# A change to a kernel

A Trainium2 kernel in raw Bass. Each change is traced through the code before it is run; then its result is given, and at the end why.

## The inputs

From the reference program:

~~~python
kernel_name = 'mk_seq_postln_d1_jaxref_r4_ed1e14'
~~~

The reference program's inputs, by name, type and shape:

~~~text
L0_attn_x: float32 [8, 512, 256]
L0_attn_Wqkv: float32 [256, 768]
L0_attn_Wout: float32 [256, 256]
L0_ffn_w1_w: float32 [1024, 256]
L0_ffn_w1_s: float32 [1024]
L0_ffn_w2_w: float32 [1024, 256]
L0_ffn_w2_s: float32 [1024]
L0_ffn_h1_w: float32 [1024, 1024]
L0_ffn_h1_s: float32 [1024]
L0_ffn_h2_w: float32 [1024, 1024]
L0_ffn_h2_s: float32 [1024]
L0_ffn_w3_w: float32 [256, 1024]
L0_ffn_w3_s: float32 [256]
~~~

## The kernel

This version passes the check below. Parts that the changes do not touch are left out, as marked.

~~~python
from contextlib import ExitStack
import numpy as np
import concourse.bass as bass
from concourse import mybir
ALU = mybir.AluOpType
ACT = mybir.ActivationFunctionType
AX = mybir.AxisListType
F32 = mybir.dt.float32
F32R = mybir.dt.float32r
U8 = mybir.dt.uint8
P = 128
NB = 8
TB = 512
NT = TB // P
D = 256
KD = D // P
H = 16
HD = D // H
HALF = HD // 2
# ... lines 20 to 24 left out
GH = 4
NG = H // GH
STEPS = NG * NT
SLOT = 64
PARTS = 3 * HD
H8 = H // 2
# ... lines 31 to 49 left out
LAG_NORM, LAG_TURN, LAG_WEIGH = 2, 3, 4
# ... lines 51 to 75 left out
OPENS = (0, 2, 3, 5)
# ... lines 77 to 95 left out
def gelu_order():
    order = {}
    for K in range(-4, TILES * PAIRS):
        p, kappa = divmod(K, TILES)
        for name, kk in raw_gelus(kappa):
            pair = p + 1 if kappa >= 24 else p
            if pair < PAIRS:
                order[pair, name, kk] = len(order)
    return order
GELU_NO = gelu_order()
def att_block(T, step):
    b, r = divmod(T - step, STEPS)
    return b if r == 0 and 0 <= b < NB else None
def split_block(T):
    b = att_block(T, SPLIT_X)
    return 2 if T == SPLIT_2 else b if b is not None and b > 2 else None
def proj_block(T, step):
    if att_block(T + 1, step) == NB - 1:
# ... lines 114 to 119 stand in the diff
    uses = []
    for kind, steps in (("A", QK_A), ("B", QK_B), ("V", V_STEP), ("P", PROJ_STEP), ("N", TURN_STEP)):
        for n, step in enumerate(steps):
            b = (proj_block if kind == "P" else att_block)(T, step)
            if b is not None and (b > 0 or step >= 0) and ((kind, n) in EARLY and (kind, b) != ("P", NB - 1)) == early:
                uses.append((kind, b, n))
    return uses
def misc_order():
    order = []
    for T in range(FFN_AT + 16 * NB):
        order += misc_uses(T, True) + misc_uses(T, False)
    return order
MISC = misc_order()
MISC_NO = {use: n for n, use in enumerate(MISC)}
def glu_unit(m, up):
    return 4 * (m // 2) + 2 * up + m % 2
def unit_of(idx):
    if idx < GLU_UNITS:
        return ("U" if idx % 4 >= 2 else "G"), 2 * (idx // 4) + idx % 2
    return "H", idx - GLU_UNITS
def slot_units(j):
    return 4 * (j + 1) if j < 4 else GLU_UNITS + j - 3
def wait_count(eng, sem, count):
    if count > 0:
        eng.wait_ge(sem, count)
def build(nc, x, xT, wqkv, wout, wffn, wh2, w3, s1, s2, sh1, sh2, s3, cos, sin, lower, upper, bias, ident, out):
    x_v = x.rearrange("(b t p) d -> b p t d", b=NB, t=NT)
    out_v = out.rearrange("(b t p) d -> b p t d", b=NB, t=NT)
    with ExitStack() as ctx:
# ... lines 149 to 153 left out
        x1_d = scratch("x1_d", (NB, P, NT, D))
# ... lines 155 to 159 left out
        def sb(name, shape, dt=F32, at=None):
            size = int(np.prod(shape[1:])) * (1 if dt == U8 else 4)
            if at is None:
                at = cursor[0]
                cursor[0] += (size + 31) // 32 * 32
            return nc.alloc_sbuf_tensor_at(name, shape, dt, offset=at)
        def bank(name):
            return ctx.enter_context(nc.psum_tensor(name, [P, 512], F32))
        def sem(name):
            return ctx.enter_context(nc.semaphore(name))
# ... lines 170 to 203 left out
        v_s = [sb(f"v_s{i}", [P, NT, H, HD, 2]) for i in range(2)]
        merged_s = [sb(f"merged_s{i}", [P, GH, P]) for i in range(2)]
        prob = [sb(f"prob{i}", [P, GH, P]) for i in range(NPROB)]
        probT = [sb(f"probT{j}", [P, GH, 2 * P]) for j in range(NT)]
        low = [sb(f"low{i}", [P, GH]) for i in range(2)]
        total = [sb(f"total{i}", [P, GH]) for i in range(2)]
        inv = [sb(f"inv{i}", [P, GH]) for i in range(2)]
        head_hi = [sb(f"head_hi{i}", [P, TB], F32R) for i in range(2)]
        head_lo = [sb(f"head_lo{i}", [P, TB], F32R) for i in range(2)]
        attT_hi, attT_lo = sb("attT_hi", [P, KD, TB], F32R), sb("attT_lo", [P, KD, TB], F32R)
        wo_hi, wo_lo = sb("wo_hi", [P, KD, D], F32R), sb("wo_lo", [P, KD, D], F32R)
        x_s = sb("x_s", [P, NT, D])
        bias_s = sb("bias_s", [P, P])
        take_s, lower_s, upper_s = (sb(n, [P, P], U8) for n in ("take_s", "lower_s", "upper_s"))
        a_end = cursor[0]
        assert a_end <= nc.sbuf_usable_end, a_end
        cursor[0] = zone_h0
        wq_f = sb("wq_f", [P, KD, 3 * D])
        wo_f = sb("wo_f", [P, KD, D])
# ... lines 223 to 228 stand in the diff
        cursor[0] = zone_q
        op_hi, op_lo = [], []
        def operand_slot(i):
            op_hi.append(sb(f"op_hi{i}", [P, QK, TB], F32R))
            op_lo.append(sb(f"op_lo{i}", [P, QK, TB], F32R))
        for i in range(2):
            operand_slot(i)
        wc_hi_lo, wc_raw = [], []
        for i in range(NW):
            wc_raw.append(sb(f"wc_raw{i}", [P, TB], at=cursor[0] + 4 * TB))
            wc_hi_lo.append(sb(f"wc{i}", [P, 2, TB], F32R))
        w3_hi = sb("w3_hi", [P, KH, D], F32R)
        w3_raw = sb("w3_raw", [P, KH, D], at=cursor[0])
        w3_lo = sb("w3_lo", [P, KH, D], F32R)
        r0, r1, r2, r3, r4 = (sb(f"r{i}", [P, QK, TB]) for i in range(5))
        raw_of = {"B11": r0, "B21": r1, "B12": r2, "B22": r3}
# ... lines 245 to 252 left out
        x1_s = sb("x1_s", [P, NT, D])
        y_s = sb("y_s", [P, NT, D])
# ... lines 255 to 257 left out
        ps_ffn = banks[0:3]
        ps_score = banks[3:5]
        ps_probT, ps_head, ps_misc = banks[5], banks[6], banks[7]
        ps_first = {("A", 0): banks[0], ("B", 0): banks[1], ("A", 1): banks[2], ("B", 1): banks[6],
                    ("V", 0): banks[7], ("V", 1): banks[5]}
        ps_tile = (banks[7], banks[0], banks[1], banks[2])
        ps_y = (banks[3:5], banks[5:7])
        ps_half = (ps_tile[QK - 1], ps_y[0][0])
        N_CONST = 9
        const_in, const_set, zero_set = sem("const_in"), sem("const_set"), sem("zero_set")
        turns_in, x0_in, x0_hi, x0_split = sem("turns_in"), [sem("x00_in"), sem("x01_in")], sem("x0_hi"), sem("x0_split")
        wattn_in = [sem("wq0_in"), sem("wq1_in"), sem("wo_in")]
        wattn_hi, wattn_split = sem("wattn_hi"), sem("wattn_split")
        xT_in, xT_hi_ready, xT_ready = sem("xT_in"), sem("xT_hi_ready"), sem("xT_ready")
        x_in = sem("x_in")
        first_done, misc_done = sem("first_done"), sem("misc_done")
        rope_read, rope_sum, qk_high, qk_low = sem("rope_read"), sem("rope_sum"), sem("qk_high"), sem("qk_low")
# ... lines 275 to 280 stand in the diff
        inv_ready, prob_ready = sem("inv_ready"), sem("prob_ready")
        head_hi_ready, att_in = sem("head_hi_ready"), [sem("att_in0"), sem("att_in1")]
        res_read = sem("res_read")
        stats_ready, mean_ready, rstd_step, rstd_ready = (
            sem("stats_ready"), sem("mean_ready"), sem("rstd_step"), sem("rstd_ready"))
        x1_ready, x1_out = sem("x1_ready"), sem("x1_out")
        bx_hi_ready, bx_ready = sem("bx_hi_ready"), sem("bx_ready")
        w_in = [sem(f"w_in{i}") for i in range(NRING)]
        w_hi_ready, w_split = sem("w_hi_ready"), sem("w_split")
        w_out = [sem(f"w_out{i}") for i in range(NRING)]
        ffn_done, tanh_ready, silu_ready, gate_ready = (
            sem("ffn_done"), sem("tanh_ready"), sem("silu_ready"), sem("gate_ready"))
        h0_hi_ready, h0_split, h1_ready = sem("h0_hi_ready"), sem("h0_split"), sem("h1_ready")
        h1_out = [sem("h1_out0"), sem("h1_out1")]
        wa_in, s_step, s_out = [sem(f"wa_in{m}") for m in range(QK)], sem("s_step"), sem("s_out")
        wc_in, wc_out = [sem(f"wc_in{i}") for i in range(NW)], [sem(f"wc_out{i}") for i in range(NW)]
        wc_hi, wc_split = sem("wc_hi"), sem("wc_split")
# ... lines 298 to 316 left out
        def move_whole(eng, g, r):
            for j in range(2):
                at, lo = HALF * (GH * g + r + 2 * j), SLOT * r
                for qk in range(2):
                    eng.dma_start(qk_s[g][lo:lo + HD, qk, j].bitcast(F32),
# ... lines 322 to 330 left out
        def _(sp):
# ... lines 332 to 357 left out
            def load_qk(b, hg):
                g, hf = 4 * b + hg, hg // 2
                sp.wait_ge(qk_out, QK_STORES * halves_made(b, hf))
                wait_count(sp, score_done, 8 * (g - 2))
                for qk in range(2):
                    for r in range(2):
                        h0 = qk * H8 + 4 * (hg % 2) + r
# ... lines 365 to 378 left out
            def move_heads(b, hg):
                g = NG * b + hg
# ... lines 381 to 383 left out
                rows = slice(64 * (hg % 2), 64 * (hg % 2) + 64)
                for dst, src in ((attT_hi, head_hi), (attT_lo, head_lo)):
                    sp.dma_start(dst[rows, hg // 2, :].bitcast(F32),
# ... lines 387 to 415 left out
            def load_raws(K):
                p, kappa = divmod(K, TILES)
# ... lines 418 to 421 left out
            def load_w(c):
                p, t = divmod(c, TILES)
                o, m = divmod(t, QK)
# ... lines 425 to 461 left out
            for T in range(STEP_END):
# ... lines 463 to 475 left out
                for hg in range(NG):
                    b = att_block(T, HEAD_STEP[hg])
                    if b is not None:
                        move_heads(b, hg)
                if T == 2:
                    load_qk(0, 2)
                for hg in range(NG):
                    b = att_block(T, QK_LOAD[hg])
                    if b is not None and (b > 0 or hg == 3):
                        load_qk(b, hg)
# ... lines 486 to 503 left out
                if T == W3_STEP:
                    sp.wait_ge(head_done, STEPS * NB)
# ... lines 506 to 530 left out
            for G in range(TILES * PAIRS):
                p, t = divmod(G, TILES)
# ... lines 533 to 548 left out
        def _(pe):
            def passes(w_h, w_l, a_h, a_l):
                return (w_h, a_h), (w_h, a_l), (w_l, a_h)
            def project_qk(acc, hf, second, kc):
                at = 2 * P * hf + P * second
                for n, (w, a) in enumerate(passes(wq_hi[:, kc, at:at + P], wq_lo[:, kc, at:at + P],
                                                  xT_hi[:, kc, :], xT_lo[:, kc, :])):
                    mm = pe.matmul(acc[:, :], w, a, start=(kc == 0 and n == 0), stop=(kc == KD - 1 and n == 2))
                return mm
            def project_v(acc, pair, kc):
                for u in range(2):
                    t = slice((2 * pair + u) * P, (2 * pair + u + 1) * P)
                    for n, (w, a) in enumerate(passes(wq_hi[:, kc, 2 * D:3 * D], wq_lo[:, kc, 2 * D:3 * D],
                                                      xT_hi[:, kc, t], xT_lo[:, kc, t])):
                        mm = pe.matmul(acc[:, u * D:(u + 1) * D], a, w, start=(kc == 0 and u == 0 and n == 0),
                                       stop=(kc == KD - 1 and n == 2), skip_group_check=True)
                return mm
            def project_out(acc, pair):
                for u in range(2):
                    t = slice((2 * pair + u) * P, (2 * pair + u + 1) * P)
                    for kc in range(KD):
                        for n, (w, a) in enumerate(passes(wo_hi[:, kc, :], wo_lo[:, kc, :],
                                                          attT_hi[:, kc, t], attT_lo[:, kc, t])):
                            mm = pe.matmul(acc[:, u * D:(u + 1) * D], a, w,
                                           start=(u == 0 and kc == 0 and n == 0),
                                           stop=(kc == KD - 1 and n == 2), skip_group_check=True)
                return mm
            def misc_free(no):
                if no == 0:
                    pe.wait_ge(v_ready, 2)
# ... lines 579 to 582 left out
                elif kind == "V":
                    pe.wait_ge(v_ready, 2 * b + n + 1)
# ... lines 585 to 588 left out
            def misc(kind, b, n):
# ... lines 590 to 593 left out
                if kind in "AB":
                    pe.wait_ge(xT_ready, b)
                    for kc in range(KD):
                        mm = project_qk(ps_misc, n, kind == "B", kc)
                elif kind == "V":
                    pe.wait_ge(xT_ready, b)
                    for kc in range(KD):
                        mm = project_v(ps_misc, n, kc)
                elif kind == "P":
                    for i in range(2):
                        pe.wait_ge(att_in[i], 32 * KD * (b + 1))
                    if acc is ps_score[0]:
                        pe.wait_ge(merged, 2 * STEPS * NB)
                    mm = project_out(acc, n)
                else:
                    pe.wait_ge(x1_ready, 2 * b + 2)
                    for t in range(NT):
                        mm = pe.transpose(acc[:, t * P:(t + 1) * P], x_s[:, t, n * P:(n + 1) * P], ident_s[:, :])
                mm.then_inc(misc_done, 1)
            def scores(T):
                b, s = divmod(T, STEPS)
                g, i = T // NT, s % NT
                src = qk_s[g % NQK]
                if i == 0:
                    pe.wait_ge(qk_in[g % NQK], qk_count(g))
                k0 = max(i - 1, 0) * P
                for j in range(2):
                    for r in range(2):
                        if j == 0:
                            wait_count(pe, merged, 2 * (T - 1) + r + 1)
                        lo = SLOT * r
                        rows = slice(lo, lo + (HD if g < WHOLE else PARTS))
                        q, k = src[rows, 0, j, i * P:(i + 1) * P], src[rows, 1, j, k0:k0 + 2 * P]
                        if g < WHOLE:
                            q, k = q.bitcast(F32), k.bitcast(F32)
                        mm = pe.matmul(ps_score[r][:, j * 2 * P:(j + 1) * 2 * P], q, k, start=True, stop=True)
                        if j == 1:
                            mm.then_inc(score_done, 1)
            def prob_transpose(T):
                pe.wait_ge(prob_ready, T + 1)
                if T == 0:
# ... lines 635 to 640 stand in the diff
            def weigh(b, hg, j):
                if j == 0:
                    pe.wait_ge(v_ready, 2 * b + 2)
                    if b == 0 and hg == 0:
                        pe.wait_ge(rope_read, 4)
# ... lines 646 to 651 stand in the diff
                                   probT[j][:, c, 0:n], start=(j == 0), stop=(j == NT - 1),
                                   skip_group_check=True)
                mm.then_inc(head_done, 1)
            def weigh_behind(T):
                b, s = divmod(T, STEPS)
                i = s % NT
                if T + LAG_WEIGH < FFN_AT:
                    tiles = ((), (0,), (1,), (2, 3))[i]
                else:
# ... lines 661 to 666 stand in the diff
                if idx < 3 and b == 0:
                    pe.wait_ge(rope_read, 4)
                    return
                if idx < 3:
                    pe.wait_ge(h1_ready, KH * (b - 1) + 5 + idx + 1)
                    return
                kind, m = unit_of(idx - 3)
                read = {"G": silu_ready, "U": gate_ready, "H": h1_ready}[kind]
                pe.wait_ge(read, KH * b + m + 1)
            def ring_ready(b, j):
                if b == 0:
                    pe.wait_ge(w_split, j + 1)
                else:
                    pe.wait_ge(w_in[j % NRING], w_count(b, j))
            def piece(b, q):
                if q < GLU_UNITS:
                    idx, part, j = q, 0, q // 4
                else:
                    h, part = H_FIRST[q - GLU_UNITS] if q < GLU_UNITS + 8 else divmod(q - GLU_UNITS, 4)
# ... lines 686 to 693 left out
                for u in range(2):
# ... lines 695 to 705 left out
                    for n, (w, a) in enumerate(passes(hi[:, at:at + P], lo[:, at:at + P], a_h, a_l)):
                        mm = pe.matmul(acc[:, :], w, a, start=(first and n == 0), stop=(last and n == 2))
                if q < GLU_UNITS or part == 3:
                    mm.then_inc(ffn_done, 1)
# ... lines 710 to 712 left out
            zeros = probT[NT - 1][:].rearrange("p c n -> p (c n)")
            pe.wait_ge(zero_set, 1)
            warm(ps_ffn[2], zeros[:, 0:P], zeros[:, 4 * P:8 * P], 3)
            pe.wait_ge(x0_split, 1)
            pe.wait_ge(wattn_split, 1)
            for hf, second, kind in ((0, 0, "A"), (0, 1, "B"), (1, 0, "A")):
                project_qk(ps_first[kind, hf], hf, second, 0)
            pe.wait_ge(x0_split, 2)
            pe.wait_ge(wattn_split, 2)
            for second, kind in enumerate("AB"):
                project_qk(ps_first[kind, 0], 0, second, 1).then_inc(first_done, 1)
            project_qk(ps_first["A", 1], 1, 0, 1).then_inc(first_done, 1)
            for kc in range(KD):
                mm = project_qk(ps_first["B", 1], 1, 1, kc)
            mm.then_inc(first_done, 1)
            pe.wait_ge(wattn_split, 3)
            for pair in range(2):
                for kc in range(KD):
# ... lines 731 to 737 stand in the diff
                scores(T)
                uses = misc_uses(T, True) + misc_uses(T, False)
                last = [use for use in uses if (use[0], use[2]) in RAMP_LAST]
                for use in uses:
                    if use not in last:
                        misc(*use)
                if not uses or T == FFN_AT - 1:
                    warm(ps_ffn[2], wq_hi[:, 0, 0:P], wq_hi[:, 1, 0:TB],
                         WARM_WHOLE if T < WHOLE * NT else WARM_STEP)
                if T >= LAG_TURN:
                    prob_transpose(T - LAG_TURN)
                if T >= LAG_WEIGH:
                    weigh_behind(T - LAG_WEIGH)
                for use in last:
                    misc(*use)
            for T in range(FFN_AT):
                attention_step(T)
            for T in range(FFN_AT, STEP_END):
                if T < STEPS * NB:
                    scores(T)
                b, f = divmod(T - FFN_AT, STEPS)
                if T < STEPS * NB + LAG_WEIGH:
                    weigh_behind(T - LAG_WEIGH)
                if T < STEPS * NB + LAG_TURN:
                    prob_transpose(T - LAG_TURN)
# ... lines 763 to 775 left out
            def third(U):
                p, u = divmod(U, ROWS)
                b, m = 2 * p + (u >= KH), u if u < KH else (QK + u - KH if u < KH + QK else u - KH - QK)
                pe.wait_ge(h2_split, U + 1)
                for t in range(NT):
# ... lines 781 to 785 left out
                    for n, (w, a) in enumerate(passes(w3_hi[:, m, :], w3_lo[:, m, :],
                                                      h2_hi[U % NH2][:, tok], h2_lo[U % NH2][:, tok])):
                        mm = pe.matmul(ps_y[b % 2][t // 2][:, (t % 2) * D:(t % 2 + 1) * D], a, w,
                                       start=(u % KH == 0 and t % 2 == 0 and n == 0),
                                       stop=(u % KH == KH - 1 and n == 2), skip_group_check=True)
                    if u % KH == KH - 1 and t % 2 == 1:
                        mm.then_inc(y_done, 1)
# ... lines 793 to 809 left out
            def halved_tile(G):
                p, t = divmod(G, TILES)
# ... lines 812 to 817 left out
                for half in range(2):
                    tok = HALVES[half]
                    for kk in range(QK):
                        at = slice(kk * P, (kk + 1) * P)
                        for n, (wt, a) in enumerate(passes(w[:, 0, at], w[:, 1, at],
                                                           op_hi[(PRODUCTS * p + o) % NOP][:, kk, tok],
                                                           op_lo[(PRODUCTS * p + o) % NOP][:, kk, tok])):
                            mm = pe.matmul(ps_half[half][:, tok], wt, a, start=(o == 5 and kk == 0 and n == 0),
                                           stop=(kk == QK - 1 and n == 2), skip_group_check=True)
                    if o == 6 and half == 0:
                        mm.then_inc(h2_mm, 1)
                        third(ROWS * PAIRS - 4)
                        third(ROWS * PAIRS - 3)
                mm.then_inc(h2_mm, 1)
            def tile(G):
                p, t = divmod(G, TILES)
                o, m = divmod(t, QK)
# ... lines 835 to 841 left out
                for kk in range(QK):
# ... lines 843 to 845 left out
                    for n, (wt, a) in enumerate(passes(w[:, 0, at], w[:, 1, at],
                                                       op_hi[O % NOP][:, kk, :], op_lo[O % NOP][:, kk, :])):
                        mm = pe.matmul(ps_tile[m][:, :], wt, a, start=(o in OPENS and kk == 0 and n == 0),
                                       stop=(kk == QK - 1 and n == 2), skip_group_check=True)
                mm.then_inc(h2_mm, 1)
            pe.wait_ge(head_read, NG * NB)
            pe.wait_ge(mask_done, STEPS * NB)
            pe.wait_ge(merged, 2 * STEPS * NB)
# ... lines 854 to 866 left out
        def _(act):
            def stage_v(b, pair, src):
                wait_count(act, head_done, STEPS * (b - 1))
                dst = v_s[b % 2][:, 2 * pair:2 * pair + 2].rearrange("p t h d x -> p (t h d) x")
                act.activation(dst[:, :, 0], src[:, :], ACT.Copy).then_inc(v_ready, 1)
            def qk_top(b, hf):
                act.wait_ge(rope_sum, rotated(b, hf))
                wait_count(act, qk_out, QK_STORES * (halves_made(b, hf) - 1))
                dst = half1_hi if b == 0 else qk_hi
                act.activation(dst[:], rope_p[:], ACT.Copy).then_inc(qk_high, 1)
            def copy_scores(T):
                for r in range(2):
                    act.wait_ge(score_done, 2 * T + r + 1)
                    wait_count(act, exp_done, T - 1)
                    act.activation(merged_s[T % 2][:, r::2, :],
                                   ps_score[r][:, :].rearrange("p (h n) -> p h n", h=2)[:, :, P:2 * P],
                                   ACT.Copy).then_inc(copied, 1)
            def exponentials(T):
                act.wait_ge(low_ready, T + 1)
                wait_count(act, probT_done, T - NPROB + 1)
                wait_count(act, inv_ready, T - 1)
                for c in range(GH):
                    a = act.activation(prob[T % NPROB][:, c, :], merged_s[T % 2][:, c, :], ACT.Exp,
# ... lines 890 to 895 stand in the diff
                wait_count(act, att_in[g % 2], 32 * (g // 2))
                act.activation(head_hi[g % 2][:, :], ps_head[:, :], ACT.Copy).then_inc(head_hi_ready, 1)
            def bx_top(b, kc):
                act.wait_ge(misc_done, MISC_NO["N", b, kc] + 1)
                wait_count(act, ffn_done, UNITS * (b - 1) + GLU_UNITS)
                act.activation(bx_hi[:, kc, :], misc_bank("N", b, kc)[:, :], ACT.Copy).then_inc(bx_hi_ready, 1)
            def gate_tanh(b, m):
                act.wait_ge(ffn_done, UNITS * b + glu_unit(m, 0) + 1)
                wait_count(act, gate_ready, KH * b + m - 1)
                act.activation(silu_s[m % 2][:], ps_ffn[glu_unit(m, 0) % 3][:, :], ACT.Tanh,
                               scale=s1_half[:, m:m + 1]).then_inc(tanh_ready, 1)
            def h0_top(b, m):
# ... lines 908 to 913 stand in the diff
                act.activation(h0_hi[:, m, :], h0_s[m % 2][:], ACT.Copy).then_inc(h0_hi_ready, 1)
            def h1_copy(b, m):
                idx = GLU_UNITS + m
                act.wait_ge(ffn_done, UNITS * b + idx + 1)
                if m < 2:
                    act.wait_ge(h0_split, KH * (b + 1))
                else:
                    act.wait_ge(h1_out[m % 2], 16 * (KH // 2 * b + m // 2))
                act.activation(h1_s[m % 2][:], ps_ffn[idx % 3][:, :], ACT.Copy).then_inc(h1_ready, 1)
            def weight_top(j):
                act.wait_ge(w_in[j % NRING], w_count(0, j))
                act.activation(ring_hi[j % NRING][:], ring_raw[j % NRING][:], ACT.Copy).then_inc(w_hi_ready, 1)
            def raw_gelu(pair, name, kk):
                raw = raw_of[name][:, kk, :]
                act.wait_ge(raw_in[name, kk], 16 * (pair + 1))
                act.activation(raw, raw, ACT.Gelu,
                               scale=sh1_s[:, kk + QK * (name[1] == "2"):kk + QK * (name[1] == "2") + 1]
                               ).then_inc(gelu_ready, 1)
            def raw_gelus_of(K):
                p, kappa = divmod(K, TILES)
# ... lines 934 to 937 left out
            def operand_top(K):
                p, kappa = divmod(K, TILES)
                o, kk = divmod(kappa, QK)
# ... lines 941 to 951 left out
                act.activation(op_hi[O % NOP][:, kk, :], source[o][:, kk, :], ACT.Copy).then_inc(op_high, 1)
            def w_top(c):
                act.wait_ge(wc_in[c % NW], 16 * (c // NW + 1))
                act.activation(wc_hi_lo[c % NW][:, 0, :], wc_raw[c % NW][:], ACT.Copy).then_inc(wc_hi, 1)
            def tile_read(G):
                p, t = divmod(G, TILES)
                m = t % QK
                act.wait_ge(h2_mm, G + 1)
                if t < QK:
                    act.activation(u2[:, m, :], ps_tile[m][:, :], ACT.Copy).then_inc(p1_ready, 1)
# ... lines 962 to 967 left out
            def h2_top(U):
                act.wait_ge(h2_ready, U + 1)
                wait_count(act, w3_done, U - NH2 + 1)
                act.activation(h2_hi[U % NH2][:], h2_s[U % NH2][:], ACT.Copy).then_inc(h2_hi_ready, 1)
            def sum_gelu(U):
                p, u = divmod(U, ROWS)
                m = u if u < KH else (QK + u - KH if u < KH + QK else u - KH - QK)
                if U == ROWS * PAIRS - 1:
                    for half in range(2):
# ... lines 977 to 982 left out
                        act.activation(h2_hi[U % NH2][:, tok], h2_s[U % NH2][:, tok], ACT.Copy).then_inc(h2_hi_ready, 1)
# ... lines 984 to 989 left out
            act.activation(wq_hi[:, 0], wq_f[:, 0], ACT.Copy).then_inc(wattn_hi, 1)
            for kc in range(KD):
                act.wait_ge(x0_in[kc], 16)
                act.activation(xT_hi[:, kc], xT_raw[:, kc], ACT.Copy).then_inc(x0_hi, 1)
            act.wait_ge(wattn_in[1], 16)
            for cols in (slice(0, 2 * D), slice(2 * D, 3 * D)):
                act.activation(wq_hi[:, 1, cols], wq_f[:, 1, cols], ACT.Copy).then_inc(wattn_hi, 1)
# ... lines 997 to 1003 left out
            for T in range(STEP_END):
                f = (T - FFN_AT) % STEPS
                b = ffn_block(T, f)
                if T == LOAD_2:
                    act.wait_ge(misc_done, MISC_NO["B", 1, 1] + 1)
                    act.dma_start(xT_raw[:], xT[2]).then_inc(xT_in, 16)
                a = att_block(T, TURN_STEP[1] + 1)
                if a is not None and a > 0:
                    bx_top(a, 1)
                if b is not None:
                    for m in SILU_EARLY.get(f, ()):
                        gate_tanh(b, m)
                for n in range(2):
                    a = att_block(T, V_STEP[n] + 1)
                    if a is not None and a > 0:
                        act.wait_ge(misc_done, MISC_NO["V", a, n] + 1)
                        stage_v(a, n, ps_misc)
                if T < STEPS * NB and T % NT:
# ... lines 1022 to 1027 stand in the diff
                a = att_block(T, TURN_STEP[0])
                if a is not None:
                    bx_top(a, 0)
                    if a == 0:
                        bx_top(a, 1)
                for hg in range(NG):
                    a = att_block(T, HEAD_STEP[hg])
                    if a is not None:
                        head_top(a, hg)
                for m in range(KH):
                    done = ffn_block(T, H1_STEP[m])
                    if done is not None:
                        h1_copy(done, m)
                for hf in range(2):
                    a = att_block(T, QK_B[hf] + 2)
                    if a is not None and a > 0:
                        qk_top(a, hf)
# ... lines 1045 to 1047 left out
                if T == WO_STEP:
                    act.wait_ge(wattn_in[2], 16)
                    act.activation(wo_hi[:], wo_f[:], ACT.Copy).then_inc(wattn_hi, 1)
# ... lines 1051 to 1053 left out
                if T == W3_SPLIT:
                    act.wait_ge(w3_scaled, 1)
                    act.activation(w3_hi[:], w3_raw[:], ACT.Copy).then_inc(w3_high, 1)
# ... lines 1057 to 1074 left out
        def _(dve):
# ... lines 1076 to 1092 left out
            def merge(T):
                for r in range(2):
                    dst = merged_s[T % 2][:, r::2, :]
                    src = ps_score[r][:, :].rearrange("p (h n) -> p h n", h=2)[:, :, 0:P]
                    if T % NT == 0:
                        dve.wait_ge(score_done, 2 * T + r + 1)
                        wait_count(dve, exp_done, T - 1)
                        dve.tensor_tensor(dst, src, bias_s[:].unsqueeze(1).broadcast_to([P, 2, P]),
                                          ALU.add).then_inc(merged, 1)
                    else:
                        dve.wait_ge(copied, 2 * (T - T // NT - 1) + r + 1)
                        dve.nop(nofuse=True)
                        dve.copy_predicated(dst, take_s[:].unsqueeze(1).broadcast_to([P, 2, P]),
                                            src).then_inc(merged, 1)
                dve.wait_ge(merged, 2 * T + 2)
                wait_count(dve, exp_done, T - 1)
                dve.tensor_reduce(low[T % 2][:], merged_s[T % 2][:], AX.X, ALU.min).then_inc(low_ready, 1)
            def masks(T):
                b, s = divmod(T, STEPS)
                g, i = T // NT, s % NT
                turned = ps_probT[:, :].rearrange("p (c n) -> p c n", c=GH)
                dve.wait_ge(probT_done, T + 1)
# ... lines 1115 to 1121 stand in the diff
            def inverse(T):
                dve.wait_ge(exp_done, T + 1)
                wait_count(dve, prob_ready, T - 1)
                dve.reciprocal(inv[T % 2][:], total[T % 2][:]).then_inc(inv_ready, 1)
            def head_low(b, hg):
                g = NG * b + hg
                dve.wait_ge(head_hi_ready, g + 1)
                dve.tensor_tensor(head_lo[g % 2][:, :], ps_head[:, :], head_hi[g % 2][:, :].bitcast(F32),
                                  ALU.subtract).then_inc(head_read, 1)
            def residual(b, pair):
                dve.wait_ge(misc_done, MISC_NO["P", b, pair] + 1)
                if pair == 0:
                    dve.wait_ge(x_in, 16 * (b + 1))
                r = x_s[:, 2 * pair:2 * pair + 2, :]
                dve.tensor_tensor(r, misc_bank("P", b, pair)[:, :].rearrange("p (t d) -> p t d", t=2), r,
                                  ALU.add).then_inc(res_read, 1)
                dve.wait_ge(res_read, 2 * b + pair + 1)
# ... lines 1139 to 1146 left out
            def normed(src, mv, pair, b, rstd_sem, ready):
                dve.wait_ge(rstd_sem, 2 * b + pair + 1)
                for u in range(2):
                    t = 2 * pair + u
                    op = dve.tensor_scalar(src[:, t, :], src[:, t, :], mv[:, t, 0:1], rstd[:, t:t + 1],
                                           ALU.subtract, ALU.mult)
                op.then_inc(ready, 1)
            def bx_low(b, kc):
                dve.wait_ge(bx_hi_ready, KD * b + kc + 1)
                dve.tensor_tensor(bx_lo[:, kc, :], misc_bank("N", b, kc)[:, :], bx_hi[:, kc, :].bitcast(F32),
                                  ALU.subtract).then_inc(bx_ready, 1)
# ... lines 1158 to 1173 left out
            def weight_bottom(j):
                dve.wait_ge(w_hi_ready, j + 1)
                dve.tensor_tensor(ring_lo[j % NRING][:], ring_raw[j % NRING][:], ring_hi[j % NRING][:].bitcast(F32),
                                  ALU.subtract).then_inc(w_split, 1)
            def operand_bottom(K):
                p, kappa = divmod(K, TILES)
                o, kk = divmod(kappa, QK)
                O = PRODUCTS * p + o
                dve.wait_ge(op_high, K + 1)
                dve.tensor_tensor(op_lo[O % NOP][:, kk, :], source[o][:, kk, :], op_hi[O % NOP][:, kk, :].bitcast(F32),
                                  ALU.subtract).then_inc(op_split, 1)
            def sum_t1(K):
                p, kappa = divmod(K, TILES)
# ... lines 1187 to 1189 left out
                dve.tensor_tensor(r2[:, kk, :], r2[:, kk, :], r0[:, kk, :], ALU.subtract).then_inc(t1_ready, 1)
            dve.wait_ge(wattn_hi, 1)
            dve.tensor_tensor(wq_lo[:, 0], wq_f[:, 0], wq_hi[:, 0].bitcast(F32), ALU.subtract).then_inc(wattn_split, 1)
            for kc in range(KD):
                dve.wait_ge(x0_hi, kc + 1)
                dve.tensor_tensor(xT_lo[:, kc], xT_raw[:, kc], xT_hi[:, kc].bitcast(F32),
                                  ALU.subtract).then_inc(x0_split, 1)
            for part, cols in enumerate((slice(0, 2 * D), slice(2 * D, 3 * D))):
                dve.wait_ge(wattn_hi, part + 2)
                dve.tensor_tensor(wq_lo[:, 1, cols], wq_f[:, 1, cols], wq_hi[:, 1, cols].bitcast(F32),
                                  ALU.subtract).then_inc(wattn_split, 1)
            dve.wait_ge(turns_in, 32)
            def first_rotate(hf, dst):
# ... lines 1203 to 1206 left out
                dve.tensor_tensor(rope_p[:, 0, :], first[:, :], cos_s[:], ALU.mult)
                dve.tensor_tensor(rope_q[:, 1, :], first[:, :], sin_s[:], ALU.mult).then_inc(rope_read, 1)
                dve.wait_ge(first_done, 2 * hf + 2)
                dve.tensor_tensor(rope_q[:, 0, :], second[:, :], sin_s[:], ALU.mult)
                dve.tensor_tensor(rope_p[:, 1, :], second[:, :], cos_s[:], ALU.mult).then_inc(rope_read, 1)
                dve.wait_ge(rope_read, 2 * hf + 2)
                dve.tensor_tensor(dst[:, 0, :], rope_p[:, 0, :], rope_q[:, 0, :], ALU.subtract)
                dve.tensor_tensor(dst[:, 1, :], rope_p[:, 1, :], rope_q[:, 1, :], ALU.add).then_inc(rope_sum, 1)
            first_rotate(0, half0)
            first_rotate(1, rope_p)
            dve.wait_ge(const_in, 16 * N_CONST)
            dve.tensor_scalar(take_s[:], bias_s[:], 1.0, None, ALU.is_gt)
            dve.tensor_scalar(lower_s[:], lower_f[:], 0.5, None, ALU.is_gt)
            dve.tensor_scalar(upper_s[:], upper_f[:], 0.5, None, ALU.is_gt).then_inc(const_set, 1)
            dve.memset(neg_half[:], -0.5).then_inc(const_set, 1)
            dve.tensor_scalar(s1_half[:], s1_s[:], 0.5, None, ALU.mult).then_inc(const_set, 1)
# ... lines 1223 to 1229 stand in the diff
                if LAG_NORM <= T < STEPS * NB + LAG_NORM:
                    inverse(T - LAG_NORM)
                if b is not None:
                    for m in GATE_EARLY.get(f, ()):
                        gating(b, m)
                a = proj_block(T, PROJ_STEP[1] + 1)
                if a is not None:
                    residual(a, 1)
                a = att_block(T, TURN_STEP[1] + 1)
                if a is not None and a > 0:
                    bx_low(a, 1)
                if b is not None:
                    for m in SILU_EARLY.get(f, ()):
                        swish(b, m)
                if T >= FFN_AT:
                    rotations(T)
                if T < STEPS * NB:
# ... lines 1247 to 1249 left out
                if LAG_TURN <= T < STEPS * NB + LAG_TURN:
                    masks(T - LAG_TURN)
# ... lines 1252 to 1264 left out
                for hg in range(NG):
                    a = att_block(T, HEAD_STEP[hg])
                    if a is not None:
                        head_low(a, hg)
# ... lines 1269 to 1282 left out
                if T == WO_STEP + 1:
                    dve.wait_ge(wattn_hi, 4)
                    dve.tensor_tensor(wo_lo[:], wo_f[:], wo_hi[:].bitcast(F32), ALU.subtract).then_inc(wattn_split, 1)
# ... lines 1286 to 1292 left out
                if T == W3_SPLIT:
                    dve.wait_ge(w3_high, 1)
                    dve.tensor_tensor(w3_lo[:], w3_raw[:], w3_hi[:].bitcast(F32), ALU.subtract).then_inc(w3_split, 1)
# ... lines 1296 to 1304 left out
            def tile_sum(G):
                p, t = divmod(G, TILES)
                o, m = divmod(t, QK)
# ... lines 1308 to 1339 left out
            def last_bottom(half):
# ... lines 1341 to 1343 left out
                dve.tensor_tensor(h2_lo[U % NH2][:, tok], h2_s[U % NH2][:, tok], h2_hi[U % NH2][:, tok].bitcast(F32),
                                  ALU.subtract).then_inc(h2_split, 1)
            def h2_bottom(U):
                dve.wait_ge(h2_hi_ready, U + 1)
                wait_count(dve, w3_done, U - NH2 + 1)
                dve.tensor_tensor(h2_lo[U % NH2][:], h2_s[U % NH2][:], h2_hi[U % NH2][:].bitcast(F32),
                                  ALU.subtract).then_inc(h2_split, 1)
            units = {TILES * p + tile_of(u): ROWS * p + u for p in range(PAIRS) for u in range(ROWS)}
            for G in range(TILES * PAIRS + 2):
                p, t = divmod(G, TILES)
# ... lines 1354 to 1375 left out
        def _(pool):
            def rotate(b, hf):
                n = 2 * b + hf
                pool.wait_ge(rope_read, 2 * n + 2)
                pool.tensor_tensor(rope_p[:, 0, :], rope_p[:, 0, :], rope_q[:, 0, :], ALU.subtract)
                pool.tensor_tensor(rope_p[:, 1, :], rope_p[:, 1, :], rope_q[:, 1, :], ALU.add).then_inc(rope_sum, 1)
            def qk_bottom(b, hf):
# ... lines 1383 to 1386 left out
                pool.tensor_tensor(lo[:], rope_p[:], hi[:].bitcast(F32), ALU.subtract).then_inc(qk_low, 1)
            def x_bottom(b):
                pool.wait_ge(xT_hi_ready, b)
                pool.tensor_tensor(xT_lo[:], xT_raw[:], xT_hi[:].bitcast(F32), ALU.subtract).then_inc(xT_ready, 1)
            def h0_bottom(b, m):
                pool.wait_ge(h0_hi_ready, KH * b + m + 1)
                pool.tensor_tensor(h0_lo[:, m, :], h0_s[m % 2][:], h0_hi[:, m, :].bitcast(F32),
                                   ALU.subtract).then_inc(h0_split, 1)
            def weight_bottom(j):
                pool.wait_ge(w_hi_ready, j + 1)
                pool.tensor_tensor(ring_lo[j % NRING][:], ring_raw[j % NRING][:], ring_hi[j % NRING][:].bitcast(F32),
                                   ALU.subtract).then_inc(w_split, 1)
# ... lines 1399 to 1416 left out
            def normalise(T):
                pool.wait_ge(inv_ready, T + 1)
                p = prob[T % NPROB]
                pool.tensor_tensor(p[:], p[:], inv[T % 2][:].unsqueeze(2).broadcast_to([P, GH, P]),
# ... lines 1421 to 1425 left out
            def sums_of_weights(m, part):
                a11, a12, a21, a22 = wa[m][:, 0:TB], wa[m][:, TB:2 * TB], wb[m][:, 0:TB], wb[m][:, TB:2 * TB]
                if part == 0:
# ... lines 1429 to 1431 left out
                    pool.tensor_tensor(a21, a11, a21, ALU.subtract).then_inc(s_step, 1)
                else:
                    pool.wait_ge(s_step, 4 * m + 2)
                    pool.tensor_tensor(a11, a22, a11, ALU.subtract).then_inc(s_step, 1)
                    pool.wait_ge(s_step, 4 * m + 3)
                    pool.tensor_tensor(a12, a12, a11, ALU.subtract).then_inc(s_step, 1)
            def operand_sums(K):
                p, kappa = divmod(K, TILES)
                if 4 <= kappa < 8:
# ... lines 1441 to 1443 left out
                    pool.tensor_tensor(r4[:, kk, :], r3[:, kk, :], r2[:, kk, :], ALU.subtract).then_inc(t3_ready, 1)
                if 5 <= kappa < 9:
                    kk = kappa - 5
                    pool.wait_ge(t1_ready, QK * p + kk + 1)
                    pool.wait_ge(op_split, TILES * p + kk + 1)
                    pool.tensor_tensor(r0[:, kk, :], r3[:, kk, :], r2[:, kk, :], ALU.subtract).then_inc(t2_ready, 1)
                if 12 <= kappa < 16:
                    kk = kappa - 12
                    pool.wait_ge(t2_ready, QK * p + kk + 1)
                    pool.wait_ge(op_split, TILES * p + QK + kk + 1)
                    pool.tensor_tensor(r1[:, kk, :], r1[:, kk, :], r0[:, kk, :], ALU.subtract).then_inc(n4_ready, 1)
            def w_bottom(c):
                pool.wait_ge(wc_hi, c + 1)
                pool.tensor_tensor(wc_hi_lo[c % NW][:, 1, :], wc_raw[c % NW][:],
                                   wc_hi_lo[c % NW][:, 0, :].bitcast(F32), ALU.subtract).then_inc(wc_split, 1)
            for pt in probT[::-1]:
# ... lines 1460 to 1471 stand in the diff
                        rotate(a, hf)
                a = proj_block(T, PROJ_STEP[0])
                if a is not None:
                    inverse_deviation(a, 0, meanvar, mean_ready, rstd_step, rstd_ready)
                a = proj_block(T, PROJ_STEP[1] + 1)
                if a is not None:
                    inverse_deviation(a, 1, meanvar, mean_ready, rstd_step, rstd_ready)
                if b is not None:
                    for m in HIGH_STEP.get(f, ()):
                        h0_bottom(b, m)
                for hf in range(2):
                    a = att_block(T, QK_B[hf] + 2)
                    if a is not None and a > 0:
                        qk_bottom(a, hf)
                for j in range(NRING):
                    if T == RAW_STEP[j] + 1:
# ... lines 1488 to 1503 left out
            for G in range(TILES * PAIRS):
                p, t = divmod(G, TILES)
# ... lines 1506 to 1515 left out
def constants():
    theta = (1.0 / 10000.0 ** (np.arange(HALF, dtype=np.float32) / HALF)).astype(np.float32)
    freqs = np.arange(TB, dtype=np.float32)[:, None] * theta[None, :]
    scale = np.array([-1.0 / np.sqrt(HD), 1.0], np.float32)[:, None, None, None]
# ... lines 1520 to 1564 left out
~~~

## The check

Each version is built for the chip and then run in the instruction-level simulator with its race detector on. The run must end, and the outputs must be finite and agree with the reference within bounds. A version can fail by a data race, a semaphore race, a deadlock, NaN or inf, wrong values, a read of memory that it has not written, or a refusal by the build. The simulator fills memory that was never written with NaN and refuses most reads of bytes that still belong to an earlier tile.

## Change 1, to the kernel above

~~~diff
--- before.py
+++ after.py
@@ -114,6 +114,9 @@
         return NB - 1
     b = att_block(T, step)
     return b if b != NB - 1 else None
+def plain_count(T):
+    T = min(T, STEPS - 1)
+    return T - T // NT
 def ffn_block(T, step=0):
     return att_block(T, FFN_AT + step)
 def misc_uses(T, early):
@@ -223,6 +226,7 @@
         lower_f, upper_f = sb("lower_f", [P, P]), sb("upper_f", [P, P])
         half1_hi, half1_lo = sb("half1_hi", [P, 2, TB], F32R), sb("half1_lo", [P, 2, TB], F32R)
         half0 = sb("half0", [P, 2, TB])
+        vdiff = sb("vdiff", [P, NT - 1, H, HD, 2])
         assert cursor[0] <= zone_h0_end
         cursor[0] = zone_q
         wa, wb = ([sb(f"{n}{m}", [P, HID]) for m in range(QK)] for n in ("wa", "wb"))
@@ -275,6 +279,8 @@
         qk_out = sem("qk_out")
         qk_in = [sem(f"qk_in{i}") for i in range(NQK)]
         v_ready = sem("v_ready")
+        plain_done, vdiff_ready = sem("plain_done"), sem("vdiff_ready")
+        upper_clear = sem("upper_clear")
         score_done, copied, merged, low_ready = sem("score_done"), sem("copied"), sem("merged"), sem("low_ready")
         exp_done, probT_done, mask_done = sem("exp_done"), sem("probT_done"), sem("mask_done")
         head_done, head_read = sem("head_done"), sem("head_read")
@@ -635,6 +641,8 @@
                     pe.wait_ge(v_ready, 2)
                 else:
                     pe.wait_ge(mask_done, T)
+                    if T <= STEPS:
+                        wait_count(pe, plain_done, plain_count(T - 1))
                 for c in range(GH):
                     mm = pe.transpose(ps_probT[:, c * P:(c + 1) * P], prob[T % NPROB][:, c, :], ident_s[:, :])
                 mm.then_inc(probT_done, 1)
@@ -646,6 +654,19 @@
                     else:
                         pe.wait_ge(head_read, NG * b + hg)
                 n = 2 * P if j < NT - 1 else P
+                if b == 0 and j > 0:
+                    pe.wait_ge(vdiff_ready, 1)
+                    for c in range(GH):
+                        mm = pe.matmul(ps_head[32 * c:32 * c + 32, j * P:(j + 1) * P],
+                                       vdiff[:, j - 1, hg * GH + c].rearrange("p d x -> p (d x)"),
+                                       probT[j][:, c, 0:P], start=False, stop=(j == NT - 1), skip_group_check=True)
+                    if j < NT - 1:
+                        for c in range(GH):
+                            mm = pe.matmul(ps_head[32 * c:32 * c + 32, (j + 1) * P:(j + 2) * P],
+                                           v_s[0][:, j, hg * GH + c].rearrange("p d x -> p (d x)"),
+                                           probT[j][:, c, P:2 * P], start=False, stop=False, skip_group_check=True)
+                    mm.then_inc(head_done, 1)
+                    return
                 for c in range(GH):
                     mm = pe.matmul(ps_head[32 * c:32 * c + 32, j * P:j * P + n],
                                    v_s[b % 2][:, j, hg * GH + c].rearrange("p d x -> p (d x)"),
@@ -661,6 +682,8 @@
                     tiles = range(NT) if i == NT - 1 else ()
                 if tiles:
                     pe.wait_ge(mask_done, T + 1)
+                    if b == 0:
+                        wait_count(pe, plain_done, plain_count(T))
                 for j in tiles:
                     weigh(b, s // NT, j)
             def bank_free(b, idx):
@@ -731,7 +754,7 @@
                     mm = project_v(ps_first["V", pair], pair, kc)
                 mm.then_inc(first_done, 1)
             pe.wait_ge(const_in, 16 * N_CONST)
-            pe.wait_ge(zero_set, 6)
+            pe.wait_ge(zero_set, 7)
             warm(ps_score[0], wq_hi[:, 0, 0:P], wq_hi[:, 1, 0:TB], WARM_FIRST)
             pe.wait_ge(rope_read, 4)
             def attention_step(T):
@@ -890,6 +913,12 @@
                                        bias=low[T % 2][:, c:c + 1], scale=-1.0,
                                        accum_out=total[T % 2][:, c:c + 1])
                 a.then_inc(exp_done, 1)
+            def plain(T):
+                g, i = divmod(T, NT)
+                act.wait_ge(probT_done, T + 1)
+                wait_count(act, head_done, NT * (g - 1) + i)
+                act.activation(probT[i - 1][:, :, P:2 * P], ps_probT[:, :].rearrange("p (c n) -> p c n", c=GH),
+                               ACT.Copy).then_inc(plain_done, 1)
             def head_top(b, hg):
                 g = NG * b + hg
                 act.wait_ge(head_done, NT * (g + 1))
@@ -908,6 +937,7 @@
                 act.wait_ge(gate_ready, KH * b + m + 1)
                 if b == 0:
                     act.wait_ge(qk_out, QK_STORES)
+                    act.wait_ge(head_done, STEPS)
                     for g in range(WHOLE):
                         act.wait_ge(qk_in[g], qk_count(g))
                 wait_count(act, ffn_done, UNITS * b)
@@ -1022,6 +1052,8 @@
                     copy_scores(T)
                 if 1 <= T < STEPS * NB + 1:
                     exponentials(T - 1)
+                if LAG_TURN <= T < STEPS + LAG_TURN and (T - LAG_TURN) % NT:
+                    plain(T - LAG_TURN)
                 for m in HIGH_STEP.get(f, ()):
                     if b is not None:
                         h0_top(b, m)
@@ -1115,7 +1147,9 @@
                 wait_count(dve, head_done, NT * (g - 1) + i + 1)
                 dve.nop(nofuse=True)
                 op = dve.copy_predicated(probT[i][:, :, 0:P], lower_s[:].unsqueeze(1).broadcast_to([P, GH, P]), turned)
-                if i > 0:
+                if i > 0 and b > 0:
+                    if b == 1 and s < NT:
+                        dve.wait_ge(upper_clear, i)
                     op = dve.copy_predicated(probT[i - 1][:, :, P:2 * P],
                                              upper_s[:].unsqueeze(1).broadcast_to([P, GH, P]), turned)
                 op.then_inc(mask_done, 1)
@@ -1223,7 +1257,7 @@
             dve.wait_ge(const_set, 3)
             dve.tensor_tensor(s12_half[:], s1_half[:], s2_s[:], ALU.mult).then_inc(const_set, 1)
             dve.wait_ge(const_set, 4)
-            dve.wait_ge(zero_set, 6)
+            dve.wait_ge(zero_set, 7)
             for T in range(STEP_END):
                 f = (T - FFN_AT) % STEPS
                 b = ffn_block(T, f)
@@ -1460,12 +1494,22 @@
                 pool.memset(pt[:], 0.0).then_inc(zero_set, 1)
             for v in v_s:
                 pool.memset(v[:].rearrange("p t h d x -> p (t h d) x")[:, :, 1], 0.0).then_inc(zero_set, 1)
+            pool.memset(vdiff[:].rearrange("p t h d x -> p (t h d) x")[:, :, 1], 0.0).then_inc(zero_set, 1)
             qk_bottom(0, 1)
             for T in range(STEP_END):
                 f = (T - FFN_AT) % STEPS
                 b = ffn_block(T, f)
                 if LAG_NORM <= T < STEPS * NB + LAG_NORM:
                     normalise(T - LAG_NORM)
+                if T == 1:
+                    pool.wait_ge(v_ready, 2)
+                    v = v_s[0][:].rearrange("p t h d x -> p t (h d) x")[:, :, :, 0]
+                    pool.tensor_tensor(vdiff[:].rearrange("p t h d x -> p t (h d) x")[:, :, :, 0], v[:, 1:NT], v[:, 0:NT - 1],
+                                       ALU.subtract).then_inc(vdiff_ready, 1)
+                if T in (18, 19, 20):
+                    j = T - 18
+                    pool.wait_ge(head_done, STEPS - NT + j + 1)
+                    pool.memset(probT[j][:, :, P:2 * P], 0.0).then_inc(upper_clear, 1)
                 for hf in range(2):
                     a = att_block(T, QK_B[hf] + 1)
                     if a is not None and a > 0:
~~~

### Trace

1. Hunks in order.
- `plain_count`: the number of T' ≤ T with T' % NT nonzero, capped at 15.
- `vdiff`: [P, 3, 16, 16, 2] F32 at the end of `zone_h0`.
- Semaphores `plain_done`, `vdiff_ready`, `upper_clear`.
- `prob_transpose`: an added wait on `plain_done` before `ps_probT` (bank 5) is rewritten.
- `weigh`: for b == 0 and j > 0, `vdiff` times the lower half and `v_s[0]` times the upper half, into `ps_head` (bank 6).
- `weigh_behind`: an added `plain_done` wait. `zero_set` goes from 6 to 7 on PE and DVE.
- `plain(T)` on ACT: all of `ps_probT` into `probT[i-1][:, :, P:2P]`.
- `h0_top`: waits `head_done` 16.
- `masks`: the upper copy only for b > 0, with `upper_clear` waits in group 4.
- Pool: the `vdiff` memset, the `vdiff` subtraction at T = 1, and three `probT` memsets at T = 18, 19, 20.

2. Algebra. Before, query tile i received v[i]·L·p + v[i-1]·U·p. Now it receives v[i-1]·p + (v[i]-v[i-1])·L·p. These agree if U is the complement of L. `merge` picks the earlier block exactly where `take_s` holds and the current one elsewhere, so each of the 128 columns has one source, which fits complementary masks. `constants()` is left out where the masks are filled. Values stay finite, and the subtraction costs only fp32 rounding.

3. PSUM bits in `weigh`. At j = 0 the old path with `start=True` writes columns 0:256 for each 32-row quadrant. At j = 1 `vdiff[:, 0]` adds into 128:256 (bits set), then `v_s[0][:, 1]` goes to 256:384 with bits clear, so it overwrites. At j = 3 only the `vdiff[:, 2]` product runs, into 384:512, with stop. Each call gives one `head_done`, as before. Each quadrant's start clears only its own bits.

4. Space. `zone_h0`: `wq_f` 6144, `wo_f` 2048, two masks 1024, `half1_hi/lo` 8192, `half0` 4096, `vdiff` 3·16·16·2·4 = 6144; total 27648 bytes. The zone constant is left out. If `h0_hi` and `h0_lo` have eight 2 KiB rows each, the zone holds 32768.

5. Life of `vdiff`. Its odd lanes are zeroed by the seventh `zero_set` increment (4 `probT`, 2 `v_s`, 1 `vdiff`). PE waits for 7. The even lanes are written by Pool after `v_ready` 2, and PE waits `vdiff_ready` 1. Last read: group 3, j = 3, `head_done` 16. `h0_top` at b = 0 waits `head_done` 16 before writing `h0_hi`, and `h0_bottom` follows `h0_hi_ready`. Overwriting `v_s[0]` for block 2 waits `head_done` 16, which follows the `vdiff_ready` wait on PE, so Pool's read is ordered too. Operands are SBUF only, so none is in PSUM, which Pool cannot access.

6. Counts for `plain_done`. `plain` runs for T = 1, 2, 3, 5, ... 15, twelve times. `prob_transpose(2)` waits plain_count(1) = 1; T = 5 waits plain_count(4) = 3; T = 16 waits 15 - 3 = 12. `weigh_behind(1)` waits 1 and reads `probT[0]`; `weigh_behind(15)` waits 12. Every rewrite of bank 5 follows both readers.

7. Does `plain` overwrite an upper half still being read? For T = 5, g = 1, i = 1: it waits `head_done` 1, which is `weigh(0, 0, 0)`, the last reader of `probT[0]`. For T = 15: `head_done` 8 + 3 = 11, which is group 2, j = 2. The initial memset precedes through `zero_set` → PE → `probT_done`.

8. Return to masked writes. Pool at T = 18 waits `head_done` 13 (group 3, j = 0), then clears `probT[0]`; at 19 it waits 14, at 20 it waits 15. `masks(17)` waits `upper_clear` 1, `masks(18)` 2, `masks(19)` 3. Each clear precedes the predicated write that needs it. No stale weights survive.

9. Deadlock? PE step 17 runs `weigh_behind(13)` and gives 13; step 18 gives 14; step 19 gives 16. Step 19's transpose needs `normalise(16)`, which Pool issues first in its T = 18. `masks(17)` on DVE step 20 needs Pool's step 18. ACT step T waits on `prob_transpose(T-3)` of PE step T. The V reader `stage_v` stands before `plain`, and the A/B readers sit on DVE. `head_top` of group g is needed only by the next group's `weigh`. FFN_AT is left out; block 0's FFN must follow its projection, which places it later than step 19. No cycle shows.

10. Who touches bank 5 at one time? For T = 1: ACT does `act.wait_ge(probT_done, T + 1)`, then reads `ps_probT[:, :]` on all 128 partitions. DVE does `dve.wait_ge(probT_done, T + 1)`, then `copy_predicated(probT[i][:, :, 0:P], ..., turned)`, where `turned` is the same 2 KiB bank on the same partitions. The two are released by the same increment.

11. Is there another wait between them? `plain` has only `head_done`, NT·(g-1)+i, which PE raises. `masks` has only `head_done` one higher. `masks` never waits for `plain_done`, and `plain` never waits for `mask_done` T+1. The PE waits of step 6 order both readers before the next transpose, not against each other. For T = 1 both `head_done` counts are nonpositive, so nothing at all stands between. The SBUF destinations, `probT[1]` lower and `probT[0]` upper, are disjoint; the clash is the PSUM bank alone.

12. Are two reads harmless? The Trainium skill's page "PSUM — Partial Sum Buffer" says not: ScalarE and VectorE reading one bank and quadrant at once raise PSUM_COLLISION and can return wrong data, even with no write involved. Elsewhere in the printed code ACT and DVE take turns on a bank: `merge` waits `copied`, `head_low` waits `head_hi_ready`, `bx_low` waits `bx_hi_ready`. The new pair is the one without a turn, and it recurs twelve times. Whether the detector counts a read against a read is not settled by the printed lines.

13. Weighing. Bits, counts, lifetimes and the hand-back to block 1 close. The one fault is the unordered ACT and DVE reading of `ps_probT`, first met at T = 1. The forecast is a bank conflict, with real doubt because both sides only read; if the detector accepts that pairing, nothing else found would stop the version.

Verdict before the run: it fails with a data race (chance of passing: 42 in 100).

### Result

The version failed with a data race.

~~~text
PsumBankConflict: PSUM bank conflict (core 0): DVE READ(bank5) and the earlier Activation READ(bank5) both use PSUM bank 5, partitions 0-31, and nothing orders them: the earlier instruction is Activation instruction #36 and engine DVE is only synchronized with Activation instructions through #30.
Prior Instruction I-10226 : ACT Activation wait:S[probT_done]>=2 out=[dt.float32@probT0_104_set+128:[[1024, 128], [256, 4], [1, 128]]] in=[dt.float32@bank5_set:[[512, 128], [1, 512]], 0, 1, 0] func=ActivationFunctionType.Copy  update:S[plain_done]++1
Current Instruction I-13430 : DVE CopyPredicated out=[dt.float32@probT1_105_set:[[1024, 128], [256, 4], [1, 128]]] in=[dt.uint8@lower_s_125_set:[[128, 128], [0, 4], [1, 128]], dt.float32@bank5_set:[[512, 128], [1, 512]]]  update:S[mask_done]++1
~~~

## Trying a fix

Steps 10 and 11 found this fault: Activation I-10226, `plain(1)`, and DVE I-13430, the lower copy of `masks(1)`, both read bank 5 after the same `probT_done` count of 2. DVE is synchronized only through Activation #30, not #36. `masks` must wait for `plain_done`.

~~~diff
--- before.py
+++ after.py
@@ -1146,4 +1146,6 @@
                 dve.wait_ge(probT_done, T + 1)
                 wait_count(dve, head_done, NT * (g - 1) + i + 1)
+                if b == 0:
+                    wait_count(dve, plain_done, plain_count(T))
                 dve.nop(nofuse=True)
                 op = dve.copy_predicated(probT[i][:, :, 0:P], lower_s[:].unsqueeze(1).broadcast_to([P, GH, P]), turned)
~~~

In block 0 `plain_count(T)` includes `plain(T)` itself, so DVE reads bank 5 only after ACT has finished; the next transpose already waits for both. The new risk is a cycle: ACT needs `copied` and `low_ready` work first, but the printed order puts `merge` before `masks` and `copy_scores` before `plain`, so none closes. Left-out lines, the complement of the masks and the space for `vdiff` keep some doubt. Chance of passing: 85 in 100.

The patched version passed the check.

The patched version passed, which confirms the cure and the absence of a cycle in the simulator; it was not run on a chip. It gives up the overlap of the two reads. Two corrections to the forecast: "includes `plain(T)` itself" fails at T = 0, 4, 8 and 12, which have no `plain`, and ACT raises `copied` itself. "The printed order puts `merge` before `masks`" guesses at left-out lines 1247 to 1249.

## Why change 1 failed

The rule is in the message and in the Trainium skill's PSUM page: two engines may not use one bank and quadrant together, even when both only read. Before the change DVE was the only reader of the turned weights in bank 5, and PE's wait on `mask_done` kept the next transpose behind it. One reader needed no turn.

On a chip, the skill page measured overlapping ScalarE and VectorE reads raising PSUM_COLLISION and mostly returning wrong data, so the harm is real if the reads overlap in time. The failing version on a chip: not run.

The trace in hindsight. The forecast of the trace was right, and steps 10 and 11 decided it. Step 12's doubt whether the detector counts a read against a read is settled: it does.

Step 9 is false in "`head_top` of group g is needed only by the next group's `weigh`": `move_heads` sends `head_hi` and `head_lo` to `attT_hi` and `attT_lo`, and the "P" projection waits `att_in`.

Step 2 assumed complementary masks, step 4 the size of `h0_hi` and `h0_lo`, and step 9 `FFN_AT`, all from left-out lines. The patched version bears out their outcomes in the simulator: values agree, it builds and it ends. The trace named no second fault.

To carry over. When a change gives a second engine its own read of a PSUM bank and quadrant that another engine already reads, check that waits, direct or by way of other engines, place one read after the other's completion. Waits that only protect the bank's next rewrite do not order the two reads.
